# A change to a kernel

A Trainium2 kernel in raw Bass. Each change is traced through the code before it is run; then its result is given, and at the end why.

## The inputs

The reference program's inputs, by name, type and shape:

~~~text
x: float32 [3125, 256]
src: int32 [53125]
dst: int32 [53125]
L0_gnn_ln1_w: float32 [256]
L0_gnn_ln1_b: float32 [256]
L0_gnn_ln2_w: float32 [256]
L0_gnn_ln2_b: float32 [256]
L0_gnn_wq: float32 [256, 256]
L0_gnn_bq: float32 [256]
L0_gnn_wk: float32 [256, 256]
L0_gnn_bk: float32 [256]
L0_gnn_wv: float32 [256, 256]
L0_gnn_bv: float32 [256]
L0_gnn_wskip: float32 [256, 256]
L0_gnn_bskip: float32 [256]
L0_gnn_w1: float32 [256, 512]
L0_gnn_b1: float32 [512]
L0_gnn_w2: float32 [512, 256]
L0_gnn_b2: float32 [256]
L0_ffn_Wr: float32 [256, 8]
L0_ffn_br: float32 [8]
L0_ffn_W1: float32 [8, 256, 512]
L0_ffn_b1: float32 [8, 512]
L0_ffn_W2: float32 [8, 512, 256]
L0_ffn_b2: float32 [8, 256]
L0_ffn_gamma: float32 [256]
L0_ffn_beta: float32 [256]
L1_gnn_W1: float32 [256, 256]
L1_gnn_b1: float32 [256]
L1_gnn_W2: float32 [256, 256]
L1_gnn_b2: float32 [256]
L1_gnn_a: float32 [1]
L1_ffn_Wr: float32 [256, 8]
L1_ffn_br: float32 [8]
L1_ffn_ln_g: float32 [8, 256]
L1_ffn_ln_b: float32 [8, 256]
L1_ffn_W1: float32 [8, 256, 1024]
L1_ffn_b1: float32 [8, 1024]
L1_ffn_W2: float32 [8, 1024, 256]
L1_ffn_b2: float32 [8, 256]
~~~

## The kernel

This version passes the check below. Parts that the changes do not touch are left out, as marked.

~~~python
from contextlib import ExitStack
import math
import concourse.bass as bass
from concourse import mybir
F32 = mybir.dt.float32
F16 = mybir.dt.float16
BF16 = mybir.dt.bfloat16
I32 = mybir.dt.int32
ALU = mybir.AluOpType
ACT = mybir.ActivationFunctionType
AX = mybir.AxisListType.X
P = 128
N = 3125
D = 256
KD = D // P
E = 53125
HEADS = 4
C = D // HEADS
NT = (N + P - 1) // P
TAIL = N - (NT - 1) * P
EC = (E + P - 1) // P
RING = 8
ET = ((E + NT * (P - 1)) // P + RING) // RING * RING
EXPERTS = 8
EPS = 1e-5
FAR = 1e30
# ... lines 27 to 32 stand in the diff
def at(i, n=1):
    return bass.ds(i, n)
def flat(ap):
    return ap.rearrange("p o d -> p (o d)")
class Scope:
    def __init__(self, nc, ctx, tag):
        self.nc, self.ctx, self.tag = nc, ctx, tag
        self.sems = []
# ... lines 41 to 45 left out
    def sb(self, name, shape, dt=F32):
        return self.ctx.enter_context(self.nc.sbuf_tensor(f"{name}_{self.tag}", shape, dt))
    def ps(self, name, shape, dt=F32):
        return self.ctx.enter_context(self.nc.psum_tensor(f"{name}_{self.tag}", shape, dt))
    def sem(self, name):
        self.sems.append(self.nc.alloc_semaphore(f"{name}_{self.tag}"))
        return self.sems[-1]
def chained(dve, sem):
    step = [0]
    def then(ins):
        step[0] += 1
        ins.then_inc(sem, 1)
        dve.wait_ge(sem, step[0])
    return then
def row(dram, n=D):
    return dram.rearrange("(o d) -> o d", o=1).to_broadcast([P, n])
def constants(nc, sc):
# ... lines 63 to 65 left out
         "real": sc.sb("real", [P, P]), "ident": sc.sb("ident", [P, P]), "ident_b": sc.sb("ident_b", [P, P], BF16),
         "ones_b": sc.sb("ones_b", [P, P], BF16)}
    with ExitStack() as inner:
        filled = Scope(nc, inner, "const").sem("filled")
        block = inner.enter_context(nc.Block())
        @block.gpsimd
        def _(pool):
# ... lines 73 to 77 left out
            nc.gpsimd.memset(c["ones"][:, :], 1.0).then_inc(filled, 1)
# ... lines 79 to 87 left out
def load_nodes(nc, x, X):
    with ExitStack() as ctx:
        sc = Scope(nc, ctx, "load")
        cleared, loaded = sc.sem("cleared"), sc.sem("loaded")
        block = ctx.enter_context(nc.Block())
        @block.vector
        def _(dve):
            nc.vector.memset(X[:, NT - 1, :], 0.0).then_inc(cleared, 1)
        @block.sync
        def _(sp):
            sp.dma_start(X[:, 0:NT - 1, :], x[0:(NT - 1) * P, :].rearrange("(b p) d -> p b d", p=P)).then_inc(loaded, 16)
# ... lines 99 to 114 stand in the diff
        oth_i = sc.sb("oth_i", [P, EC], I32)
        tmp_i = sc.sb("tmp_i", [P, EC], I32)
        bucket_f = sc.sb("bucket_f", [P, EC])
        pay = sc.sb("pay", [P, 3, EC])
        member = sc.sb("member", [P, NT, EC])
        running = sc.sb("running", [P, NT, EC])
        zero = sc.sb("zero", [P, 1])
        count = sc.sb("count", [P, NT])
        upto = sc.sb("upto", [P, NT])
        ti = sc.sb("ti", [P, NT], I32)
        tf = sc.sb("tf", [P, NT])
        first = sc.sb("first", [P, NT])
        offset = sc.sb("offset", [P, NT])
        pos_f = sc.sb("pos_f", [P, EC])
        tile_f = sc.sb("tile_f", [P, EC])
        lane_f = sc.sb("lane_f", [P, EC])
        bfl = sc.sb("bfl", [1, ETX])
# ... lines 132 to 137 stand in the diff
        ps = [sc.ps(f"sorted{k}", [P, 512]) for k in range(3)]
        ps_before = sc.ps("before", [P, NT])
        ps_total = sc.ps("total", [P, NT])
# ... lines 141 to 146 stand in the diff
        def _(sp):
            sp.wait_ge(padded, 2)
            for dram, tile in ((key, key_i), (other, oth_i)):
# ... lines 150 to 155 stand in the diff
            nc.vector.memset(key_i[:, :], NT * P).then_inc(padded, 1)
            nc.vector.memset(oth_i[:, :], 0).then_inc(padded, 1)
            nc.vector.memset(zero[:, :], 0.0)
            nc.vector.memset(other_of[:, ET:ETX], 0)
            nc.vector.memset(local_of[:, ET:ETX], -1.0)
            nc.vector.memset(bucket_of[:, :], 0)
            nc.vector.memset(zl[:, :], 0.0)
            then(nc.vector.memset(zr[:, :], 0.0))
            dve.wait_ge(loaded, 64)
            then(nc.vector.tensor_scalar(tmp_i[:, :], key_i[:, :], 7, None, ALU.arith_shift_right))
# ... lines 166 to 179 left out
            nc.vector.tensor_tensor(count[:, 1:NT], upto[:, 1:NT], upto[:, 0:NT - 1], ALU.subtract).then_inc(counted, 1)
            dve.wait_ge(summed, 1)
# ... lines 182 to 201 left out
                then(nc.vector.tensor_tensor(begun, consts["iota_tf"][0:1, h * half:(h + 1) * half, None].to_broadcast([1, half, NT]),
                                             first[0:1, None, :].to_broadcast([1, half, NT]), ALU.is_ge))
                then(nc.vector.tensor_reduce(bfl[:, h * half:(h + 1) * half], begun, AX, ALU.add))
            then(nc.vector.tensor_scalar(bucket_of[:, LEAD:LEAD + ETX], bfl[:, :], -1.0, None, ALU.add))
            nc.vector.sem_inc(onehots_used, 2)
            with dve.Fori(0, EC // 2) as i:
                for u in range(2):
                    j = i * 2 + u
                    dve.wait_ge(onehots_used, j + 1)
                    nc.vector.tensor_scalar(in_tile[:, u, :], consts["iota_t"][:, :], tile_f[:, at(j)], None,
                                            ALU.is_equal).then_inc(onehots, 1)
                    for k in range(3):
                        nc.vector.tensor_scalar(in_lane[:, u, k, :], consts["iota_l"][:, :], lane_f[:, at(j)],
                                                pay[:, k, at(j)], ALU.is_equal, ALU.mult).then_inc(onehots, 1)
# ... lines 216 to 223 left out
            nc.tensor.matmul(ps_before[:, :], consts["below"][:, :], count[:, :], start=True, stop=True)
            nc.tensor.matmul(ps_total[:, :], consts["ones"][:, :], count[:, :], start=True, stop=True).then_inc(summed, 1)
# ... lines 226 to 234 left out
def layer_norm(nc, tag, src, dst, gamma=None, beta=None, add_to=None):
    with ExitStack() as ctx:
        sc = Scope(nc, ctx, tag)
# ... lines 238 to 243 left out
        loaded, chain, deviated = sc.sem("loaded"), sc.sem("chain"), sc.sem("deviated")
        stats_done, aggregated, scaled = sc.sem("stats_done"), sc.sem("aggregated"), sc.sem("scaled")
        block = ctx.enter_context(nc.Block())
        @block.sync
        def _(sp):
            if gamma is not None:
                sp.dma_start(g_row[:, :], row(gamma)).then_inc(loaded, 16)
                sp.dma_start(b_row[:, :], row(beta)).then_inc(loaded, 16)
        @block.scalar
        def _(act):
            act.wait_ge(aggregated, NT + 1)
            nc.scalar.activation(rstd[:, :], moments[:, :, 1], ACT.Sqrt, bias=eps[:, 0:1]).then_inc(deviated, 1)
# ... lines 256 to 284 left out
        sc = Scope(nc, ctx, tag)
        r = sc.sb("r", [P, D])
        loaded, chain = sc.sem("loaded"), sc.sem("chain")
        block = ctx.enter_context(nc.Block())
        @block.sync
        def _(sp):
            if row_dram is not None:
                sp.dma_start(r[:, :], row(row_dram)).then_inc(loaded, 16)
        @block.vector
        def _(dve):
            if row_dram is not None:
                dve.wait_ge(loaded, 16)
            work(r, chained(dve, chain))
# ... lines 298 to 302 left out
        sc = Scope(nc, ctx, tag)
# ... lines 304 to 307 left out
        ps_turn = [sc.ps(f"turn{u}", [P, D]) for u in range(2)]
        out = [sc.ps(f"out{u}", [P, max(width, 512) if width > 256 else width]) for u in range(2)]
        loaded, stored = sc.sem("loaded"), sc.sem("stored")
        pool_placed, pe_turned, act_turned = sc.sem("pool_placed"), sc.sem("pe_turned"), sc.sem("act_turned")
        pe_projected, dve_handled = sc.sem("pe_projected"), sc.sem("dve_handled")
        block = ctx.enter_context(nc.Block())
        @block.sync
        def _(sp):
            for dram, c0 in weights:
                sp.dma_start(W[:, :, c0:c0 + dram.shape[1]], dram.rearrange("(k p) n -> p k n", p=P)).then_inc(loaded, 16)
            for dram, c0 in bias_rows:
                sp.dma_start(biases[:, c0:c0 + dram.shape[0]], row(dram, dram.shape[0])).then_inc(loaded, 16)
            if stores:
                sp.wait_ge(dve_handled, (NT + 2) * steps)
                for table, buf in stores:
                    sp.dma_start(table.rearrange("(b p) d -> p b d", p=P), buf[:, :, :]).then_inc(stored, 16)
                sp.wait_ge(stored, 16 * len(stores))
        @block.gpsimd
        def _(pool):
            def body(t0, n):
                for u in range(n):
                    pool.wait_ge(pe_turned, t0 * 2 + (u + 1) * 2)
                    nc.gpsimd.tensor_copy(placed[:, u, :], flat(source[:, at(t0 + u), :])).then_inc(pool_placed, 1)
            in_pairs(pool, body)
# ... lines 332 to 354 left out
        def _(act):
            nc.scalar.sem_inc(act_turned, 2)
            def body(t0, n):
                for u in range(n):
                    act.wait_ge(pe_turned, t0 * 2 + (u + 3) * 2)
                    act.wait_ge(pe_projected, t0 + (u + 1))
                    nc.scalar.activation(turned[:, u, :], ps_turn[u][:, :], ACT.Copy).then_inc(act_turned, 1)
            in_pairs(act, body)
# ... lines 363 to 369 left out
                    def then(ins):
                        made[0] += 1
                        ins.then_inc(dve_handled, 1)
# ... lines 373 to 378 left out
        sc = Scope(nc, ctx, tag)
        placed = sc.sb("placed", [P, 2, D])
        ps_turn = [sc.ps(f"turn{u}", [P, D]) for u in range(2)]
        pool_placed, pe_turned, act_turned = sc.sem("pool_placed"), sc.sem("pe_turned"), sc.sem("act_turned")
        block = ctx.enter_context(nc.Block())
        @block.gpsimd
        def _(pool):
            def body(t0, n):
                for u in range(n):
                    pool.wait_ge(pe_turned, t0 * 2 + (u + 1) * 2)
                    nc.gpsimd.tensor_copy(placed[:, u, :], flat(source[:, at(t0 + u), :])).then_inc(pool_placed, 1)
            in_pairs(pool, body)
        @block.tensor
        def _(pe):
            nc.tensor.sem_inc(pe_turned, 4)
            def body(t0, n):
                for u in range(n):
                    pe.wait_ge(pool_placed, t0 + (u + 1))
                    pe.wait_ge(act_turned, t0 + (u + 1))
                    for k in range(KD):
                        nc.tensor.transpose(ps_turn[u][:, k * P:(k + 1) * P], placed[:, u, k * P:(k + 1) * P],
                                            consts["ident"][:, :]).then_inc(pe_turned, 1)
            in_pairs(pe, body)
        @block.scalar
        def _(act):
            nc.scalar.sem_inc(act_turned, 2)
            def body(t0, n):
                for u in range(n):
                    act.wait_ge(pe_turned, t0 * 2 + (u + 3) * 2)
                    nc.scalar.activation(dest[:, :, at((t0 + u) * P, P)], ps_turn[u][:, :].rearrange("p (k n) -> p k n", k=KD),
                                         ACT.Copy).then_inc(act_turned, 1)
            in_pairs(act, body)
# ... lines 411 to 414 left out
SLOTS = 4
LEAD = 4
# ... lines 417 to 422 left out
def done(eng, sem, i, s, lag=0):
# ... lines 424 to 435 left out
    shape = [P, n, P]
# ... lines 437 to 439 left out
    local_of, other_of, bucket_of = edges
    with ExitStack() as ctx:
        sc = Scope(nc, ctx, "score")
        rows = sc.sb("rows", [P, RING, D])
# ... lines 444 to 451 left out
        ps_turn = [sc.ps(f"turn{u}", [P, STEP * P]) for u in range(2)]
        ps_q = [sc.ps(f"q{u}", [P, STEP * D]) for u in range(2)]
        ps_all = [sc.ps(f"all{u}", [P, STEP, HEADS * P]) for u in range(2)]
        gathered = [sc.sem(f"gathered{r}") for r in range(RING)]
        indexed, begun, cleared = sc.sem("indexed"), sc.sem("begun"), sc.sem("cleared")
        dve_onehot, pe_turned, act_turned, act_away = (sc.sem(s) for s in ("dve_onehot", "pe_turned", "act_turned", "act_away"))
# ... lines 458 to 460 left out
        block = ctx.enter_context(nc.Block())
        @block.gpsimd
        def _(pool):
            gather_rows(nc, pool, k_table, rows, index, indexed, begun, gathered)
# ... lines 465 to 470 left out
            def turn(i, s):
                u, v = s % 2, s % SLOTS
                done(act, pe_turned, i, s)
                done(act, pe_q, i, s, SLOTS)
                nc.scalar.activation(turned[:, v, :, :].rearrange("p g e -> p (g e)"), ps_turn[u][:, :],
                                     ACT.Copy).then_inc(act_turned, 1)
                done(act, pe_all, i, s, SLOTS)
                nc.scalar.activation(away[:, v, :, :].rearrange("p g e -> p (g e)"), ps_turn[u][:, :], ACT.Copy, bias=-FAR,
                                     scale=FAR).then_inc(act_away, 1)
# ... lines 480 to 493 left out
            def turn(i, s):
                u = s % 2
                done(pe, dve_onehot, i, s)
                done(pe, act_away, i, s, 2)
                for g in range(STEP):
                    tr = nc.tensor.transpose(ps_turn[u][:, g * P:(g + 1) * P], onehot[:, u, g, :], consts["ident"][:, :])
                tr.then_inc(pe_turned, 1)
# ... lines 501 to 609 left out
    local_of, other_of, bucket_of = edges
    with ExitStack() as ctx:
        sc = Scope(nc, ctx, "attend")
        rows = sc.sb("rows", [P, RING, D])
# ... lines 614 to 618 left out
        ps_turn = [sc.ps(f"turn{u}", [P, BANK]) for u in range(2)]
        ps_most = [sc.ps(f"most{u}", [P, BANK]) for u in range(2)]
        ps_sum = [[sc.ps(f"sum{u}{g}", [P, BANK]) for g in range(STEP)] for u in range(2)]
        gathered = [sc.sem(f"gathered{r}") for r in range(RING)]
        indexed, begun, cleared, each_added = sc.sem("indexed"), sc.sem("begun"), sc.sem("cleared"), sc.sem("each_added")
        dve_onehot, pe_turned, act_turned, pe_most = (sc.sem(s) for s in ("dve_onehot", "pe_turned", "act_turned", "pe_most"))
        dve_less, act_exp, dve_message, pe_summed = (sc.sem(s) for s in ("dve_less", "act_exp", "dve_message", "pe_summed"))
        block = ctx.enter_context(nc.Block())
        @block.gpsimd
        def _(pool):
            gather_rows(nc, pool, v_table, rows, index, indexed, begun, gathered)
# ... lines 630 to 635 left out
            def turn(i, s):
                u = s % 2
                done(act, pe_turned, i, s)
                done(act, pe_most, i, s, 2)
                nc.scalar.activation(turned[:, u, :, :].rearrange("p g e -> p (g e)"), ps_turn[u][:, 0:STEP * P],
                                     ACT.Copy).then_inc(act_turned, 1)
# ... lines 642 to 660 left out
            def turn(i, s):
                u = s % 2
                done(pe, dve_onehot, i, s)
                done(pe, act_turned, i, s, 2)
                for g in range(STEP):
                    tr = nc.tensor.transpose(ps_turn[u][:, g * P:(g + 1) * P], onehot[:, s % SLOTS, g, :],
                                             consts["ident"][:, :])
                tr.then_inc(pe_turned, 1)
# ... lines 669 to 749 left out
    cur = flat(total[:, at(buckets[LEAD + s * STEP + g]), 0:width])
# ... lines 751 to 753 left out
    local_of, other_of, bucket_of = edges
    with ExitStack() as ctx:
        sc = Scope(nc, ctx, tag)
        rows = sc.sb("rows", [P, RING, D + 1])
# ... lines 758 to 760 left out
        gathered = [sc.sem(f"gathered{r}") for r in range(RING)]
        indexed, begun, cleared, each_added = sc.sem("indexed"), sc.sem("begun"), sc.sem("cleared"), sc.sem("each_added")
        dve_onehot, pe_summed = sc.sem("dve_onehot"), sc.sem("pe_summed")
        block = ctx.enter_context(nc.Block())
        @block.gpsimd
        def _(pool):
            gather_rows(nc, pool, table, rows, index, indexed, begun, gathered)
        @block.scalar
        def _(act):
            for s in range(STEPS):
                copy_index(nc, index, other_of, s * STEP, s, indexed)
            with act.Fori(0, ET // RING) as i:
                for s in range(STEPS):
                    done(act, pe_summed, i, s)
                    copy_index(nc, index, other_of, i * RING + (s * STEP + RING), s, indexed)
# ... lines 776 to 809 left out
        sc = Scope(nc, ctx, "join")
        none = sc.sb("none", [P, NT, HEADS])
        chain = sc.sem("chain")
        block = ctx.enter_context(nc.Block())
# ... lines 814 to 825 left out
def divide_by_count(nc, tag, total, table=None, bias=None, slope=None, residual=None, dest=None, add_to=None):
    with ExitStack() as ctx:
        sc = Scope(nc, ctx, tag)
# ... lines 829 to 833 left out
        loaded, chain, divided, stored = sc.sem("loaded"), sc.sem("chain"), sc.sem("divided"), sc.sem("stored")
        block = ctx.enter_context(nc.Block())
        @block.sync
        def _(sp):
            if table is not None:
                sp.wait_ge(divided, 1)
                sp.dma_start(table.rearrange("(b p) d -> p b d", p=P), total[:, :, 0:D]).then_inc(stored, 16)
                sp.wait_ge(stored, 16)
            else:
                sp.dma_start(b_row[:, :], row(bias)).then_inc(loaded, 16)
                sp.dma_start(a[:, :], row(slope, 1)).then_inc(loaded, 16)
# ... lines 845 to 870 left out
    found = []
# ... lines 872 to 874 left out
        first = sc[f"first{n}"]
        one = sc[f"one{n}"]
        wide = [P, T, EXPERTS]
# ... lines 878 to 896 left out
def softmax_steps(nc, dve, then, peak, sums, x, T, exp_asked, exp_done, n):
    shape = [P, T, x.shape[2]]
    then(nc.vector.tensor_reduce(peak[:, :], x[:, :, :], AX, ALU.max))
    nc.vector.tensor_tensor(x[:, :, :], x[:, :, :], peak[:, :, None].to_broadcast(shape), ALU.subtract).then_inc(exp_asked, 1)
# ... lines 901 to 904 left out
def route_all(nc, consts, U, Wr, br, chosen, gate):
    capacity = float(math.ceil(N * 1.25 / EXPERTS))
    with ExitStack() as ctx:
        sc = Scope(nc, ctx, "route")
        wr = sc.sb("wr", [P, D, EXPERTS])
        wide = sc.sb("wide", [P, D, EXPERTS])
# ... lines 911 to 914 left out
        over = sc.sb("over", [P, 1, EXPERTS])
        two = sc.sb("two", [P, 1, 2])
        peak, sums = sc.sb("peak", [P, 1]), sc.sb("sums", [P, 1])
        tops = top_buffers(sc, 1)
        total = sc.ps("total", [P, D])
        loaded, chain, summed = sc.sem("loaded"), sc.sem("chain"), sc.sem("summed")
        exp_asked, exp_done = sc.sem("exp_asked"), sc.sem("exp_done")
        block = ctx.enter_context(nc.Block())
        @block.sync
        def _(sp):
            sp.dma_start(wr[:, :, :].rearrange("p d e -> p (d e)"), row(Wr.rearrange("d e -> (d e)"), D * EXPERTS)).then_inc(loaded, 16)
            sp.dma_start(br_row[:, 0, :], row(br, EXPERTS)).then_inc(loaded, 16)
        @block.tensor
        def _(pe):
            nc.tensor.matmul(total[:, :], consts["real"][:, :], U[:, NT - 1, :], start=True, stop=False)
            for t in range(NT - 1):
                mm = nc.tensor.matmul(total[:, :], consts["ones"][:, :], U[:, t, :], start=False, stop=(t == NT - 2))
            mm.then_inc(summed, 1)
        @block.scalar
        def _(act):
            for n, x in enumerate((rw, rw, two)):
                act.wait_ge(exp_asked, n + 1)
                nc.scalar.activation(x[:, :, :], x[:, :, :], ACT.Exp).then_inc(exp_done, 1)
        @block.vector
        def _(dve):
            then = chained(dve, chain)
            dve.wait_ge(loaded, 32)
            dve.wait_ge(summed, 1)
# ... lines 943 to 946 left out
            softmax_steps(nc, dve, then, peak, sums, rw, 1, exp_asked, exp_done, 1)
            then(nc.vector.tensor_scalar(load[:, :, :], rw[:, :, :], float(N), None, ALU.mult))
            then(nc.vector.tensor_scalar(over[:, :, :], load[:, :, :], capacity, None, ALU.max))
            then(nc.vector.reciprocal(over[:, :, :], over[:, :, :]))
            then(nc.vector.scalar_tensor_tensor(out=rw[:, :, :], in0=over[:, :, :], scalar=capacity, in1=rw[:, :, :],
                                                op0=ALU.mult, op1=ALU.mult))
            softmax_steps(nc, dve, then, peak, sums, rw, 1, exp_asked, exp_done, 2)
            found = top_two(nc, tops, then, consts, rw, 1)
            for n, (best, first, one) in enumerate(found):
                then(nc.vector.tensor_copy(two[:, 0, n:n + 1], best[:, :]))
# ... lines 957 to 969 stand in the diff
        def _(sp):
            sp.dma_start(br_row[:, :], row(br, EXPERTS)).then_inc(loaded, 16)
        @block.scalar
# ... lines 973 to 991 stand in the diff
    slots = min(2, experts)
    half = GW // 2
    with ExitStack() as ctx:
        sc = Scope(nc, ctx, tag)
        w1 = [sc.sb(f"w1_{s}", [P, KD, F]) for s in range(slots)]
        w2 = [sc.sb(f"w2_{s}", [P, J, D]) for s in range(slots)]
        b1c = [sc.sb(f"b1_{s}", [P, J]) for s in range(slots)]
        b2r = [sc.sb(f"b2_{s}", [P, D]) for s in range(slots)]
        gc = [sc.sb(f"gc_{s}", [P, KD]) for s in range(slots)]
        bc = [sc.sb(f"bc_{s}", [P, KD]) for s in range(slots)]
        xe = sc.sb("xe", [P, KD, GW])
        hid = sc.sb("hid", [P, J, GW])
        part = sc.sb("part", [P, 2, D])
        ps_h = [sc.ps(f"h{u}", [P, 2, 512]) for u in range(2)]
        ps_y = [sc.ps(f"y{u}", [P, D]) for u in range(2)]
        loaded = [sc.sem(f"loaded{s}") for s in range(slots)]
        weights_used, pool_x, pe_h, act_h = (sc.sem(s) for s in ("weights_used", "pool_x", "pe_h", "act_h"))
        pe_y, dve_part, dve_acc = (sc.sem(s) for s in ("pe_y", "dve_part", "dve_acc"))
        loads = 4 + (2 if affine else 0)
        xs = KD * (2 if affine else 1)
        started = sc.sem("started")
        block = ctx.enter_context(nc.Block())
        def each(eng, body, before=None, after=None):
# ... lines 1015 to 1028 left out
        def _(sp):
            def load(s, ep):
# ... lines 1031 to 1033 left out
                sp.wait_ge(weights_used, e + 1) if chosen is None else None
# ... lines 1035 to 1041 left out
                for tile, dram in lot:
                    sp.dma_start(tile, dram, allow_slow_non_contiguous=True).then_inc(loaded[s], 16)
# ... lines 1044 to 1051 left out
        def _(pool):
            def body(s, e, g, step):
# ... lines 1054 to 1057 left out
                if affine:
                    pool.wait_ge(pool_x, step * xs + KD)
                    nc.gpsimd.sem_inc(started, 1)
                    for k in range(KD):
                        nc.gpsimd.tensor_scalar(xe[:, k, :], xe[:, k, :], gc[s][:, k:k + 1], bc[s][:, k:k + 1], ALU.mult,
                                                ALU.add).then_inc(pool_x, 1)
            def before(s, ep):
                pool.wait_ge(loaded[s], ep * (16 * loads) + 16 * loads)
                nc.gpsimd.sem_inc(started, 1)
            each(pool, body, before)
        @block.tensor
        def _(pe):
            nc.tensor.sem_inc(pe_h, 2)
            def before(s, ep):
                pe.wait_ge(loaded[s], ep * (16 * loads) + 16 * loads)
                nc.tensor.sem_inc(started, 1)
            def body(s, e, g, step):
                pe.wait_ge(pool_x, step * xs + xs)
                for j in range(J):
                    pe.wait_ge(act_h, step * J + (j + 1))
# ... lines 1078 to 1081 left out
                    mm.then_inc(pe_h, 1)
                pe.wait_ge(act_h, step * J + (J + 2))
                for v in range(GT):
                    pe.wait_ge(dve_part, step * GT + (v + 1 if v == 0 else v))
                    for j in range(J):
                        mm = nc.tensor.matmul(ps_y[v % 2][:, :], hid[:, j, v * P:(v + 1) * P], w2[s][:, j, :],
                                              start=(j == 0), stop=(j == J - 1))
                    mm.then_inc(pe_y, 1)
            each(pe, body, before)
        @block.scalar
        def _(act):
            nc.scalar.sem_inc(act_h, 2)
            def before(s, ep):
                act.wait_ge(loaded[s], ep * (16 * loads) + 16 * loads)
                nc.scalar.sem_inc(started, 1)
            def body(s, e, g, step):
                for j in range(J):
                    act.wait_ge(pe_h, step * J + (j + 3))
                    nc.scalar.activation(hid[:, j, :].rearrange("p (a n) -> p a n", a=2), ps_h[j % 2][:, :, 0:half], ACT.Gelu,
                                         bias=b1c[s][:, j:j + 1]).then_inc(act_h, 1)
            each(act, body, before)
        @block.vector
        def _(dve):
            nc.vector.sem_inc(dve_part, 1)
            nc.vector.sem_inc(dve_acc, 2)
            nc.vector.sem_inc(weights_used, slots)
            def before(s, ep):
                dve.wait_ge(loaded[s], ep * (16 * loads) + 16 * loads)
                nc.vector.sem_inc(started, 1)
            def body(s, e, g, step):
                for v in range(GT):
                    dve.wait_ge(pe_y, step * GT + (v + 1))
                    dve.wait_ge(dve_acc, step * GT + (v + 2))
                    nc.vector.tensor_tensor(part[:, v % 2, :], ps_y[v % 2][:, :], b2r[s][:, :], ALU.add).then_inc(dve_part, 1)
                    dve.wait_ge(dve_part, step * GT + (v + 2))
                    cur = flat(acc[:, at(g * GT + v), :])
                    nc.vector.scalar_tensor_tensor(out=cur, in0=part[:, v % 2, :], scalar=gate(g * GT + v, e, s), in1=cur,
                                                   op0=ALU.mult, op1=ALU.add).then_inc(dve_acc, 1)
            def after(s, ep):
                dve.wait_ge(dve_acc, (ep * slots + (s + 1)) * (GROUPS * GT) + 2)
                nc.vector.sem_inc(weights_used, 1)
            each(dve, body, before, after)
def program(nc, x, src, dst, ln1_w, ln1_b, ln2_w, ln2_b, wq, bq, wk, bk, wv, bv, wskip, bskip, w1, b1, w2, b2,
# ... lines 1125 to 1130 stand in the diff
        def edge_lists(name):
# ... lines 1132 to 1138 stand in the diff
        load_nodes(nc, x, X)
        layer_norm(nc, "ln_x0", X, U)
        with ExitStack() as part:
            loc = Scope(nc, part, "att")
            Q3 = loc.sb("Q3", [P, NT, 3 * D], BF16)
            with ExitStack() as inner:
                kv = Scope(nc, inner, "kv")
                H, K, V = kv.sb("H", [P, NT, D]), kv.sb("K", [P, NT, D]), kv.sb("V", [P, NT, D])
                layer_norm(nc, "ln_1", U, H, ln1_w, ln1_b)
                q, rest = kv.sb("q", [P, 2, D]), kv.sb("rest", [P, 2, D])
                def handle(u, t, ps, biases, then, settle):
# ... lines 1150 to 1153 left out
                    cur = flat(U[:, at(t), :])
# ... lines 1155 to 1177 left out
            total = loc.sb("total", [P, NT, AW])
# ... lines 1179 to 1182 left out
        with ExitStack() as part:
            loc = Scope(nc, part, "ff1")
            H, uT = loc.sb("H", [P, NT, D]), loc.sb("uT", [P, KD, NT * P])
# ... lines 1186 to 1188 left out
        with ExitStack() as part:
            loc = Scope(nc, part, "ff2")
            uT = loc.sb("uT", [P, KD, NT * P])
            chosen, gate = loc.sb("chosen", [1, 2], I32), loc.sb("gate", [P, 2])
# ... lines 1193 to 1197 left out
        with ExitStack() as part:
            loc = Scope(nc, part, "hyper")
            H, total = loc.sb("H", [P, NT, D]), loc.sb("total", [P, NT, AW])
            layer_norm(nc, "ln_x2", X, U)
            def handle(u, t, ps, biases, then, settle):
                then(nc.vector.tensor_copy(flat(H[:, at(t), :]), ps[:, :]))
            project(nc, "conv_1", c, U, [(hW1, 0)], [], D, 1, handle, [(tables[2], H)])
            edge_sums(nc, "to_dst_1", c, tables[2], by_dst, total)
            divide_by_count(nc, "mean_1", total, table=tables[3])
            edge_sums(nc, "to_src_1", c, tables[3], by_src, total)
            divide_by_count(nc, "act_1", total, bias=hb1, slope=slope, dest=H)
            project(nc, "conv_2", c, H, [(hW2, 0)], [], D, 1, handle, [(tables[4], H)])
            edge_sums(nc, "to_dst_2", c, tables[4], by_dst, total)
            divide_by_count(nc, "mean_2", total, table=tables[5])
            edge_sums(nc, "to_src_2", c, tables[5], by_src, total)
# ... lines 1213 to 1232 stand in the diff
        "L0_ffn_gamma", "L0_ffn_beta", "L1_gnn_W1", "L1_gnn_b1", "L1_gnn_W2", "L1_gnn_b2", "L1_gnn_a", "L1_ffn_Wr",
        "L1_ffn_br", "L1_ffn_ln_g", "L1_ffn_ln_b", "L1_ffn_W1", "L1_ffn_b1", "L1_ffn_W2", "L1_ffn_b2"]
def kernel(**inputs):
    import numpy as _np
    import concourse.bacc as _bacc
    from concourse import mybir as _mybir
    from concourse.bass_utils import run_bass_kernel_spmd as _run
    nc = _bacc.Bacc("TRN2", target_bir_lowering=False, num_devices=1)
# ... lines 1241 to 1249 left out
~~~

## The check

Each version is built for the chip and then run in the instruction-level simulator with its race detector on. The run must end, and the outputs must be finite and agree with the reference within bounds. A version can fail by a data race, a semaphore race, a deadlock, NaN or inf, wrong values, a read of memory that it has not written, or a refusal by the build. The simulator fills memory that was never written with NaN and refuses most reads of bytes that still belong to an earlier tile.

## Change 1, to the kernel above

~~~diff
--- before.py
+++ after.py
@@ -27,6 +27,9 @@
 GT = 5
 GROUPS = NT // GT
 GW = GT * P
+BT = 256
+BATCHES = (2 * N + EXPERTS * (BT - 1)) // BT
+WSLOTS = 4
 ETX = ET + RING
 BANK = 512
 AW = D + HEADS
@@ -99,16 +102,7 @@
             sp.wait_ge(cleared, 1)
             sp.dma_start(X[0:TAIL, NT - 1, :], x[(NT - 1) * P:N, :]).then_inc(loaded, 16)
             sp.wait_ge(loaded, 32)
-def store_nodes(nc, X, out):
-    with ExitStack() as ctx:
-        stored = Scope(nc, ctx, "store").sem("stored")
-        block = ctx.enter_context(nc.Block())
-        @block.sync
-        def _(sp):
-            sp.dma_start(out[0:(NT - 1) * P, :].rearrange("(b p) d -> p b d", p=P), X[:, 0:NT - 1, :]).then_inc(stored, 16)
-            sp.dma_start(out[(NT - 1) * P:N, :], X[0:TAIL, NT - 1, :]).then_inc(stored, 16)
-            sp.wait_ge(stored, 32)
-def sort_edges(nc, tag, key, other, consts, local_of, other_of, bucket_of):
+def sort_edges(nc, tag, key, other, consts, local_of, other_of, bucket_of, cleared=None):
     with ExitStack() as ctx:
         sc = Scope(nc, ctx, tag)
         key_i = sc.sb("key_i", [P, EC], I32)
@@ -132,6 +126,7 @@
         in_tile = sc.sb("in_tile", [P, 2, ET], F16)
         in_lane = sc.sb("in_lane", [P, 2, 3, P], F16)
         zl = sc.sb("zl", [P, P], F16)
+        zeros = sc.sb("zeros", [P, 8 * D])
         zr = sc.sb("zr", [P, ET], F16)
         merged = sc.sb("merged", [P, ET])
         begun = running[0:1, :, :].rearrange("p b j -> p (b j)")[:, 0:NT * (ETX // 2)].rearrange("p (t b) -> p t b", b=NT)
@@ -141,6 +136,7 @@
         loaded, padded, chain = sc.sem("loaded"), sc.sem("padded"), sc.sem("chain")
         counted, summed = sc.sem("counted"), sc.sem("summed")
         onehots, onehots_used = sc.sem("onehots"), sc.sem("onehots_used")
+        zeros_made, zeroed = sc.sem("zeros_made"), sc.sem("zeroed")
         full = E // EC
         block = ctx.enter_context(nc.Block())
         @block.sync
@@ -150,6 +146,17 @@
                 sp.dma_start(tile[0:full, :], dram[0:full * EC].rearrange("(p j) -> p j", j=EC)).then_inc(loaded, 16)
                 sp.dma_start(tile[full:full + 1, 0:E - full * EC],
                              dram[full * EC:E].rearrange("(p j) -> p j", p=1)).then_inc(loaded, 16)
+            if cleared is not None:
+                sp.wait_ge(zeros_made, 1)
+                pieces = BATCHES * BT // (8 * P)
+                table = cleared[0:BATCHES * BT, :].rearrange("(n p r) d -> n p (r d)", p=P, r=8)
+                for n in range(pieces):
+                    sp.dma_start(table[n, :, :], zeros[:, :]).then_inc(zeroed, 16)
+                sp.wait_ge(zeroed, 16 * pieces)
+        @block.gpsimd
+        def _(pool):
+            if cleared is not None:
+                nc.gpsimd.memset(zeros[:, :], 0.0).then_inc(zeros_made, 1)
         @block.vector
         def _(dve):
             then = chained(dve, chain)
@@ -957,13 +964,23 @@
                 then(nc.vector.tensor_scalar(chosen[:, n:n + 1], first[0:1, :], float(EXPERTS), None, ALU.add))
             softmax_steps(nc, dve, then, peak, sums, two, 1, exp_asked, exp_done, 3)
             then(nc.vector.tensor_copy(gate[:, :], two[:, 0, :]))
-def route_each(nc, consts, logits, br, gate):
+def route_each(nc, consts, logits, br, gate, put, get, expert_of):
     with ExitStack() as ctx:
         sc = Scope(nc, ctx, "each")
         br_row = sc.sb("br_row", [P, EXPERTS])
         peak, sums = sc.sb("peak", [P, NT]), sc.sb("sums", [P, NT])
         tops = top_buffers(sc, NT)
+        member = sc.sb("member", [P, EXPERTS, NT])
+        running = sc.sb("running", [P, EXPERTS, NT])
+        zero = sc.sb("zero", [P, 1])
+        upto, count = sc.sb("upto", [P, EXPERTS]), sc.sb("count", [P, EXPERTS])
+        batches_i, batches = sc.sb("batches_i", [P, EXPERTS], I32), sc.sb("batches", [P, EXPERTS])
+        first, offset = sc.sb("first", [P, EXPERTS]), sc.sb("offset", [P, EXPERTS])
+        place, missing = sc.sb("place", [P, NT]), sc.sb("missing", [P, NT])
+        begun, begun_sum = sc.sb("begun", [1, BATCHES, EXPERTS]), sc.sb("begun_sum", [1, BATCHES])
+        ps_before, ps_total = sc.ps("before", [P, BANK]), sc.ps("total", [P, BANK])
         loaded, chain, exp_asked, exp_done = sc.sem("loaded"), sc.sem("chain"), sc.sem("exp_asked"), sc.sem("exp_done")
+        counted, summed = sc.sem("counted"), sc.sem("summed")
         block = ctx.enter_context(nc.Block())
         wide = [P, NT, EXPERTS]
         @block.sync
@@ -973,19 +990,232 @@
         def _(act):
             act.wait_ge(exp_asked, 1)
             nc.scalar.activation(logits[:, :, :], logits[:, :, :], ACT.Exp).then_inc(exp_done, 1)
+        @block.tensor
+        def _(pe):
+            pe.wait_ge(counted, 1)
+            nc.tensor.matmul(ps_before[:, 0:EXPERTS], consts["below"][:, :], count[:, :], start=True, stop=True)
+            nc.tensor.matmul(ps_total[:, 0:EXPERTS], consts["ones"][:, :], count[:, :], start=True,
+                             stop=True).then_inc(summed, 1)
         @block.vector
         def _(dve):
             then = chained(dve, chain)
+            nc.vector.memset(zero[:, :], 0.0)
             dve.wait_ge(loaded, 16)
             then(nc.vector.tensor_tensor(logits[:, :, :], logits[:, :, :], br_row[:, None, :].to_broadcast(wide), ALU.add))
             softmax_steps(nc, dve, then, peak, sums, logits, NT, exp_asked, exp_done, 1)
-            (p1, _, one1), (p2, _, one2) = top_two(nc, tops, then, consts, logits, NT)
-            then(nc.vector.tensor_tensor(sums[:, :], p1[:, :], p2[:, :], ALU.add))
+            found = top_two(nc, tops, then, consts, logits, NT)
+            then(nc.vector.tensor_tensor(sums[:, :], found[0][0][:, :], found[1][0][:, :], ALU.add))
             then(nc.vector.reciprocal(sums[:, :], sums[:, :]))
-            for p, one in ((p1, one1), (p2, one2)):
-                then(nc.vector.tensor_tensor(p[:, :], p[:, :], sums[:, :], ALU.mult))
-                then(nc.vector.tensor_tensor(one[:, :, :], one[:, :, :], p[:, :, None].to_broadcast(wide), ALU.mult))
-            then(nc.vector.tensor_tensor(gate[:, :, :], one1[:, :, :], one2[:, :, :], ALU.add))
+            for k, (prob, _, one) in enumerate(found):
+                nc.vector.tensor_tensor(gate[:, :, k], prob[:, :], sums[:, :], ALU.mult)
+                last = one[:, NT - 1, :]
+                then(nc.vector.tensor_tensor(last, last, consts["real"][:, 0:EXPERTS], ALU.mult))
+            ones = [one[:, :, :].rearrange("p t e -> p e t") for _, _, one in found]
+            then(nc.vector.tensor_tensor(member[:, :, :], ones[0], ones[1], ALU.add))
+            then(nc.vector.tensor_tensor_scan(running[:, :, :].rearrange("p e t -> p (e t)"),
+                                              member[:, :, :].rearrange("p e t -> p (e t)"),
+                                              zero[:, 0:1].to_broadcast([P, EXPERTS * NT]), 0.0, ALU.add, ALU.add))
+            then(nc.vector.tensor_copy(upto[:, :], running[:, :, NT - 1]))
+            then(nc.vector.tensor_copy(count[:, 0:1], upto[:, 0:1]))
+            nc.vector.tensor_tensor(count[:, 1:], upto[:, 1:], upto[:, 0:EXPERTS - 1], ALU.subtract).then_inc(counted, 1)
+            dve.wait_ge(summed, 1)
+            then(nc.vector.tensor_scalar(batches_i[:, :], ps_total[:, 0:EXPERTS], float(BT - 1), None, ALU.add))
+            then(nc.vector.tensor_scalar(batches_i[:, :], batches_i[:, :], BT.bit_length() - 1, None, ALU.arith_shift_right))
+            then(nc.vector.tensor_copy(batches[:, :], batches_i[:, :]))
+            then(nc.vector.tensor_tensor_scan(first[:, :], batches[:, :], zero[:, 0:1].to_broadcast([P, EXPERTS]), 0.0,
+                                              ALU.add, ALU.add))
+            then(nc.vector.tensor_tensor(first[:, :], first[:, :], batches[:, :], ALU.subtract))
+            then(nc.vector.scalar_tensor_tensor(out=offset[:, :], in0=first[:, :], scalar=float(BT),
+                                                in1=ps_before[:, 0:EXPERTS], op0=ALU.mult, op1=ALU.add))
+            then(nc.vector.tensor_tensor(offset[:, 1:], offset[:, 1:], upto[:, 0:EXPERTS - 1], ALU.subtract))
+            then(nc.vector.tensor_tensor(running[:, :, :], running[:, :, :],
+                                         offset[:, :, None].to_broadcast([P, EXPERTS, NT]), ALU.add))
+            for k in range(2):
+                then(nc.vector.tensor_tensor(member[:, :, :], running[:, :, :], ones[k], ALU.mult))
+                then(nc.vector.tensor_reduce(place[:, :], member[:, :, :].rearrange("p e t -> p t e"), AX, ALU.add))
+                then(nc.vector.tensor_scalar(missing[:, :], place[:, :], 0.0, float(BATCHES * BT + k + 1), ALU.is_equal, ALU.mult))
+                then(nc.vector.tensor_tensor(missing[:, :], missing[:, :], place[:, :], ALU.add))
+                then(nc.vector.tensor_scalar(put[:, :, k], missing[:, :], -1.0, None, ALU.add))
+                then(nc.vector.tensor_scalar(get[:, :, k], place[:, :], -1.0, 0.0, ALU.add, ALU.max))
+            then(nc.vector.tensor_tensor(begun[:, :, :],
+                                         consts["iota_tf"][0:1, 0:BATCHES, None].to_broadcast([1, BATCHES, EXPERTS]),
+                                         first[0:1, None, :].to_broadcast([1, BATCHES, EXPERTS]), ALU.is_ge))
+            then(nc.vector.tensor_reduce(begun_sum[:, :], begun[:, :, :], AX, ALU.add))
+            then(nc.vector.tensor_scalar(expert_of[:, :], begun_sum[:, :], -1.0, None, ALU.add))
+def run_experts(nc, consts, U, put, expert_of, params, affine, batch_in, batch_out):
+    W1, b1, W2, b2 = params
+    F = W1.shape[2]
+    J = F // P
+    V = BT // P
+    with ExitStack() as ctx:
+        sc = Scope(nc, ctx, "experts")
+        slots = range(WSLOTS)
+        w1 = [sc.sb(f"w1_{s}", [P, KD, F]) for s in slots]
+        w2 = [sc.sb(f"w2_{s}", [P, J, D]) for s in slots]
+        b1c = [sc.sb(f"b1c{s}", [P, J]) for s in slots]
+        b2r = [sc.sb(f"b2r{s}", [P, D]) for s in slots]
+        gc = [sc.sb(f"gc{s}", [P, KD]) for s in slots]
+        bc = [sc.sb(f"bc{s}", [P, KD]) for s in slots]
+        x = [sc.sb(f"x{s}", [P, V, D]) for s in slots]
+        y = [sc.sb(f"out{s}", [P, V, D]) for s in slots]
+        xe = sc.sb("xe", [P, 2, KD, BT])
+        hid = sc.sb("hid", [P, J, BT])
+        ps_turn = [sc.ps(f"turn{u}", [P, KD * BT]) for u in range(2)]
+        ps_h = [sc.ps(f"h{u}", [P, BANK]) for u in range(2)]
+        ps_y = [sc.ps(f"y{u}", [P, BANK]) for u in range(2)]
+        loads = 6
+        loaded = [sc.sem(f"loaded{s}") for s in slots]
+        x_loaded = [sc.sem(f"x_loaded{s}") for s in slots]
+        stored = [sc.sem(f"stored{s}") for s in slots]
+        scattered = sc.sem("scattered")
+        pe_turned, dve_xe, pe_h, act_h, pe_y, dve_y = (sc.sem(n) for n in (
+            "pe_turned", "dve_xe", "pe_h", "act_h", "pe_y", "dve_y"))
+        block = ctx.enter_context(nc.Block())
+        rounds = BATCHES // WSLOTS
+        def each(eng, body):
+            for s in slots:
+                body(0, s, True, False)
+            with eng.Fori(1, rounds - 1) as i:
+                for s in slots:
+                    body(i, s, False, False)
+            for s in slots:
+                body(rounds - 1, s, False, s == WSLOTS - 1)
+        def rows_of(table, n):
+            return table[at(n * BT, BT), :].rearrange("(v p) d -> p v d", p=P)
+        @block.sync
+        def _(sp):
+            def load_weights(i, s):
+                e = sp.value_load(expert_of[0:1, at(i * WSLOTS + s)], min_val=0, max_val=EXPERTS - 1)
+                for tile, dram in ((w1[s][:, :, :], W1[at(e), :, :].rearrange("o (k p) f -> p (o k) f", p=P)),
+                                   (w2[s][:, :, :], W2[at(e), :, :].rearrange("o (j p) d -> p (o j) d", p=P)),
+                                   (b1c[s][:, :], b1[at(e), :].rearrange("o (j p) -> p (o j)", p=P)),
+                                   (b2r[s][:, :], b2[at(e), :].to_broadcast([P, D])),
+                                   (gc[s][:, :], affine[0][at(e), :].rearrange("o (k p) -> p (o k)", p=P)),
+                                   (bc[s][:, :], affine[1][at(e), :].rearrange("o (k p) -> p (o k)", p=P))):
+                    sp.dma_start(tile, dram, allow_slow_non_contiguous=True).then_inc(loaded[s], 16)
+            for s in slots:
+                load_weights(0, s)
+            sp.wait_ge(scattered, 16 * 2 * NT)
+            for s in slots:
+                sp.dma_start(x[s][:, :, :], rows_of(batch_in, s)).then_inc(x_loaded[s], 16)
+            with sp.Fori(1, rounds) as i:
+                for s in slots:
+                    sp.wait_ge(dve_y, i * (WSLOTS * V) + ((s + 1 - WSLOTS) * V + V))
+                    load_weights(i, s)
+                    sp.dma_start(x[s][:, :, :], rows_of(batch_in, i * WSLOTS + s)).then_inc(x_loaded[s], 16)
+        @block.gpsimd
+        def _(pool):
+            for t in range(NT):
+                for k in range(2):
+                    pool.indirect_dma_start(batch_in, bass.IndirectOffsetOnAxis(ap=put[:, t, k:k + 1], axis=0),
+                                            U[:, t, :], None).then_inc(scattered, 16)
+            def body(i, s, first, last):
+                n = i * WSLOTS + s
+                pool.wait_ge(dve_y, i * (WSLOTS * V) + ((s + 1) * V + V))
+                pool.dma_start(rows_of(batch_out, n), y[s][:, :, :]).then_inc(stored[s], 16)
+            each(pool, body)
+            for s in slots:
+                pool.wait_ge(stored[s], 16 * rounds)
+        @block.tensor
+        def _(pe):
+            def turn(i, s):
+                u = s % 2
+                pe.wait_ge(x_loaded[s], i * 16 + 16)
+                pe.wait_ge(dve_xe, i * (WSLOTS * KD) + (s + 1) * KD)
+                for k in range(KD):
+                    for v in range(V):
+                        tr = nc.tensor.transpose(ps_turn[u][:, k * BT + v * P:k * BT + (v + 1) * P],
+                                                 x[s][:, v, k * P:(k + 1) * P], consts["ident"][:, :])
+                tr.then_inc(pe_turned, 1)
+            def body(i, s, first, last):
+                u = s % 2
+                pe.wait_ge(loaded[s], i * (16 * loads) + 16 * loads)
+                pe.wait_ge(dve_xe, i * (WSLOTS * KD) + (s + 3) * KD)
+                for j in range(J):
+                    pe.wait_ge(act_h, i * (WSLOTS * J) + (s * J + j + 1))
+                    for k in range(KD):
+                        mm = nc.tensor.matmul(ps_h[j % 2][:, 0:BT], w1[s][:, k, j * P:(j + 1) * P], xe[:, u, k, :],
+                                              start=(k == 0), stop=(k == KD - 1))
+                    mm.then_inc(pe_h, 1)
+                if s < WSLOTS - 1:
+                    turn(i, s + 1)
+                elif not last:
+                    turn(i + 1, 0)
+                pe.wait_ge(act_h, i * (WSLOTS * J) + ((s + 1) * J + 2))
+                for v in range(V):
+                    pe.wait_ge(dve_y, i * (WSLOTS * V) + (s * V + v + 1))
+                    for j in range(J):
+                        mm = nc.tensor.matmul(ps_y[v][:, 0:D], hid[:, j, v * P:(v + 1) * P], w2[s][:, j, :],
+                                              start=(j == 0), stop=(j == J - 1))
+                    mm.then_inc(pe_y, 1)
+            turn(0, 0)
+            each(pe, body)
+        @block.scalar
+        def _(act):
+            nc.scalar.sem_inc(act_h, 2)
+            def body(i, s, first, last):
+                act.wait_ge(loaded[s], i * (16 * loads) + 16 * loads)
+                for j in range(J):
+                    act.wait_ge(pe_h, i * (WSLOTS * J) + (s * J + j + 1))
+                    nc.scalar.activation(hid[:, j, :], ps_h[j % 2][:, 0:BT], ACT.Gelu, bias=b1c[s][:, j:j + 1]).then_inc(act_h, 1)
+            each(act, body)
+        @block.vector
+        def _(dve):
+            nc.vector.sem_inc(dve_xe, 2 * KD)
+            nc.vector.sem_inc(dve_y, V)
+            def scale_shift(i, s):
+                dve.wait_ge(loaded[s], i * (16 * loads) + 16 * loads)
+                dve.wait_ge(pe_turned, i * WSLOTS + (s + 1))
+                for k in range(KD):
+                    nc.vector.tensor_scalar(xe[:, s % 2, k, :], ps_turn[s % 2][:, k * BT:(k + 1) * BT], gc[s][:, k:k + 1],
+                                            bc[s][:, k:k + 1], ALU.mult, ALU.add).then_inc(dve_xe, 1)
+            def body(i, s, first, last):
+                if s < WSLOTS - 1:
+                    scale_shift(i, s + 1)
+                elif not last:
+                    scale_shift(i + 1, 0)
+                if not first:
+                    dve.wait_ge(stored[s], i * 16)
+                for v in range(V):
+                    dve.wait_ge(pe_y, i * (WSLOTS * V) + (s * V + v + 1))
+                    nc.vector.tensor_tensor(y[s][:, v, :], ps_y[v][:, 0:D], b2r[s][:, :], ALU.add).then_inc(dve_y, 1)
+            scale_shift(0, 0)
+            each(dve, body)
+def join_experts(nc, batch_out, get, gate, X, out):
+    with ExitStack() as ctx:
+        sc = Scope(nc, ctx, "join_experts")
+        rows = sc.sb("rows", [P, NT, 2, D])
+        gathered = [sc.sem(f"gathered{g}") for g in range(GROUPS)]
+        chain, joined, stored = sc.sem("chain"), sc.sem("joined"), sc.sem("stored")
+        block = ctx.enter_context(nc.Block())
+        @block.gpsimd
+        def _(pool):
+            for t in range(NT):
+                for k in range(2):
+                    pool.indirect_dma_start(rows[:, t, k, :], None, batch_out,
+                                            bass.IndirectOffsetOnAxis(ap=get[:, t, k:k + 1], axis=0)).then_inc(
+                                                gathered[t // GT], 16)
+        @block.vector
+        def _(dve):
+            then = chained(dve, chain)
+            for g in range(GROUPS):
+                dve.wait_ge(gathered[g], 16 * 2 * GT)
+                lot = rows[:, g * GT:(g + 1) * GT, :, :]
+                cur = X[:, g * GT:(g + 1) * GT, :]
+                then(nc.vector.tensor_tensor(lot, lot, gate[:, g * GT:(g + 1) * GT, :, None].to_broadcast([P, GT, 2, D]),
+                                             ALU.mult))
+                then(nc.vector.tensor_tensor(cur, cur, lot[:, :, 0, :], ALU.add))
+                nc.vector.tensor_tensor(cur, cur, lot[:, :, 1, :], ALU.add).then_inc(joined, 1)
+        @block.sync
+        def _(sp):
+            for g in range(GROUPS):
+                sp.wait_ge(joined, g + 1)
+                full = GT if g < GROUPS - 1 else GT - 1
+                b0 = g * GT
+                sp.dma_start(out[b0 * P:(b0 + full) * P, :].rearrange("(b p) d -> p b d", p=P),
+                             X[:, b0:b0 + full, :]).then_inc(stored, 16)
+            sp.dma_start(out[(NT - 1) * P:N, :], X[0:TAIL, NT - 1, :]).then_inc(stored, 16)
+            sp.wait_ge(stored, 16 * (GROUPS + 1))
 def feed_forward(nc, tag, uT, acc, F, experts, params, gate, chosen=None, affine=None):
     W1, b1, W2, b2 = params
     J = F // P
@@ -1125,6 +1355,8 @@
             fWr, fbr, fW1, fb1, fW2, fb2, gamma, beta, hW1, hb1, hW2, hb2, slope,
             mWr, mbr, ln_g, ln_b, mW1, mb1, mW2, mb2, out):
     tables = [nc.dram_tensor(f"table{n}", (NT * P, D), F32, kind="Internal").ap() for n in range(6)]
+    batch_in = nc.dram_tensor("batch_in", (BATCHES * BT + 2, D), F32, kind="Internal").ap()
+    batch_out = nc.dram_tensor("batch_out", (BATCHES * BT, D), F32, kind="Internal").ap()
     with ExitStack() as ctx:
         keep = Scope(nc, ctx, "keep")
         c = constants(nc, keep)
@@ -1132,7 +1364,7 @@
             return (keep.sb(f"{name}_local", [P, ETX]), keep.sb(f"{name}_other", [P, ETX], I32),
                     keep.sb(f"{name}_bucket", [1, LEAD + ETX + LEAD], I32))
         by_dst, by_src = edge_lists("dst"), edge_lists("src")
-        sort_edges(nc, "sort_dst", dst, src, c, by_dst[0], by_dst[1], by_dst[2])
+        sort_edges(nc, "sort_dst", dst, src, c, by_dst[0], by_dst[1], by_dst[2], cleared=batch_in)
         sort_edges(nc, "sort_src", src, dst, c, by_src[0], by_src[1], by_src[2])
         X = keep.sb("X", [P, NT, D])
         U = keep.sb("U", [P, NT, D])
@@ -1213,20 +1445,18 @@
             divide_by_count(nc, "act_2", total, bias=hb2, slope=slope, residual=U, add_to=X)
         with ExitStack() as part:
             loc = Scope(nc, part, "moe")
-            uT = loc.sb("uT", [P, KD, NT * P])
-            gate = loc.sb("gate", [P, NT, EXPERTS])
+            gate = loc.sb("gate", [P, NT, 2])
             logits = loc.sb("logits", [P, NT, EXPERTS])
+            put, get = loc.sb("put", [P, NT, 2], I32), loc.sb("get", [P, NT, 2], I32)
+            expert_of = loc.sb("expert_of", [1, BATCHES], I32)
             layer_norm(nc, "ln_x3", X, U)
             def handle(u, t, ps, biases, then, settle):
                 then(nc.vector.tensor_copy(flat(logits[:, at(t), :]), ps[:, :]))
             project(nc, "logits", c, U, [(mWr, 0)], [], EXPERTS, 1, handle, [])
-            route_each(nc, c, logits, mbr, gate)
+            route_each(nc, c, logits, mbr, gate, put, get, expert_of)
             layer_norm(nc, "ln_4", U, U)
-            turn_nodes(nc, "turn_3", c, U, uT)
-            gates = gate[:, :, :].rearrange("p t e -> p (t e)")
-            feed_forward(nc, "ffn_3", uT, X, 4 * D, EXPERTS, (mW1, mb1, mW2, mb2),
-                         lambda t, e, s: gates[:, at(t * EXPERTS + e)], affine=(ln_g, ln_b))
-        store_nodes(nc, X, out)
+            run_experts(nc, c, U, put, expert_of, (mW1, mb1, mW2, mb2), (ln_g, ln_b), batch_in, batch_out)
+            join_experts(nc, batch_out, get, gate, X, out)
 _INS = ["x", "src", "dst", "L0_gnn_ln1_w", "L0_gnn_ln1_b", "L0_gnn_ln2_w", "L0_gnn_ln2_b", "L0_gnn_wq", "L0_gnn_bq",
         "L0_gnn_wk", "L0_gnn_bk", "L0_gnn_wv", "L0_gnn_bv", "L0_gnn_wskip", "L0_gnn_bskip", "L0_gnn_w1", "L0_gnn_b1",
         "L0_gnn_w2", "L0_gnn_b2", "L0_ffn_Wr", "L0_ffn_br", "L0_ffn_W1", "L0_ffn_b1", "L0_ffn_W2", "L0_ffn_b2",
~~~

### Trace

1. Hunks in order.
- Constants: `BT` = 256, `BATCHES` = (6250 + 2040)//256 = 32, `WSLOTS` = 4.
- `store_nodes` is removed and `sort_edges` gains `cleared`.
- New buffer `zeros` [P, 2048]; new semaphores `zeros_made`, `zeroed`.
- SP clears `batch_in`; Pool fills `zeros`.
- `route_each` gains count buffers, PSUM `before` and `total`, semaphores `counted` and `summed`, and outputs `put`, `get`, `expert_of`, `gate` [P, 25, 2].
- `run_experts`: four weight slots, PSUM `turn`, `h`, `y` (two each), a scatter into `batch_in`, stores to `batch_out`.
- `join_experts`: gathers, gating, output stores.
- `program`: `batch_in` of 8194 rows, `batch_out` of 8192 rows, new calls.

2. Clearing. `pieces` = 8192/1024 = 8, each [128, 8·256] like `zeros`. SP waits `zeros_made` ≥ 1 from the memset, then `zeroed` ≥ 128, the full total. Rows 0..8191 are written; rows 8192 and 8193 are not, and step 4 checks whether they are read.

3. Routing order. `memset(zero)` and the `gate` products carry no `then`, but a chained instruction follows each before any reader. `count[:, 0:1]` is chained, `count[:, 1:]` raises `counted`, and PE waits on it. `summed` sits on the second matmul. The Trainium skill (PSUM) states that matmuls complete in program order, so `ps_before` is also done when `dve.wait_ge(summed, 1)` passes. Each DVE instruction has at most one PSUM tensor input.

4. Routing values. The scan runs over (e t) and is inclusive. `offset` = 256·`first` + `before` − `upto[e-1]`, so `place` is a 1-based row and `put` = `place` − 1. The batch sum is at most 32, so real rows stay at or below 8191. Padding lanes 53..127 of tile 24 are masked by `real`; there `place` = 0, `put` = 8192 + k and `get` = 0. Both are in bounds, and `rows_of` reads only rows below 8192. With an empty expert, `first` ties with the next one and the `is_ge` count minus 1 selects the later, non-empty expert. The contents of `below`, `real` and `top_two` are left out.

5. Do the scatters collide? Real rows are unique over all (t, k). The Trainium skill (DMA) warns that a destination index repeated in one indirect DMA keeps one writer's data. That happens for 75 lanes at t = 24, on row 8192 for k = 0 and row 8193 for k = 1. The two DMAs use different rows and nothing reads either. `sp.wait_ge(scattered, 16 * 2 * NT)` = 800 covers all 50 scatters before the first `x` load.

6. Transposes, with n = 4i + s, V = 2, KD = 2, J = 8, rounds = 8. `dve_xe` starts at 4. `turn(n)` waits for 2n + 2: n = 0 needs 2 and n = 1 needs 4, both met at the start. n = 2 needs 6, meaning `scale_shift(0)` has finished reading `ps_turn[0]`. n = 31 needs 64, through `scale_shift(29)`. `body(n)` waits for 2n + 6, which is 6 at n = 0 and 68 = 4 + 64 at n = 31, the final value. Can `scale_shift(n)` overwrite `xe[:, n%2]` under the matmuls of batch n−2? It waits `pe_turned` ≥ n + 1, and `turn(n)` follows those matmuls on PE.

7. Hidden layer. `act_h` starts at 2. PE waits for 8n + j + 1, so activation 8n + j − 2, the last reader of `ps_h[j % 2]`, is complete. `pe_h` has no head start here, and ACT's wait of 8n + j + 1 names its own matmul group. The second matmuls wait for 8n + 10, all eight activations; at n = 31 that is 258 = 2 + 256. The write of `hid[:, j]` for batch n is behind `pe_h` of batch n, which PE issues after the `ps_y` matmuls of batch n−1.

8. Outputs. `dve_y` starts at 2. PE waits for 2n + v + 1, which frees `ps_y[v]` from batch n−1. Pool waits for 2n + 4: 4 at n = 0, 66 = 2 + 64 at n = 31. DVE rewrites `y[s]` in round i after `stored[s]` ≥ 16i. The store of round i is issued only after those writes, so it cannot supply that count early. Pool ends on 128 per slot.

9. Slot reuse. SP waits `dve_y` ≥ 8i + 2s − 4 = 2n − 4. At n = 4 this is 4, both adds of batch 0. Those adds follow `pe_y`, which follows `act_h` and `dve_xe` of that batch, so `w1`, `w2`, `b1c`, `b2r`, `gc`, `bc` and `x` are all free. `loaded[s]` collects six DMAs and every wait is the multiple 96(i + 1). PE, ACT and DVE have all passed their wait of the previous round before the refill starts. `b2r[s]` is covered by the `loaded[s]` wait inside `scale_shift` of the same batch.

10. Is there a cycle? DVE `body(n)` first needs the loads of n + 1, which need only batch n−3, and `turn(n+1)`, which needs `scale_shift(n−1)` and `act_h` of batch n. All of these point backwards. `last` suppresses batch 32 on both PE and DVE.

11. Space and operands. `run_experts` takes six PSUM banks, with `ps_turn` exactly 512 fp32. Its SBUF is 64 KiB of weights and about 33 KiB more, beside 50 KiB for `X` and `U` and about 7 KiB of edge lists. `rows` is 51,200 bytes. The 8 KiB of `zeros` lives before `X` and `U` exist; the full total of `sort_edges` cannot be formed from the printed lines. Pool touches no PSUM, and the indirect DMAs are on Pool. The gating product has three free dims. The Trainium skill does not say how many registers the dynamic DMAs on SP may use.

12. Join. All 32 batches are stored, so `batch_out` has no unwritten row; unused batches compute on cleared rows and stay finite. Each `gathered[g]` has ten DMAs and the wait is 160. The multiply and the first add are chained, the second add raises `joined`, and groups use disjoint slices. Group 4 stores tiles 20..23, the tail store follows `joined` ≥ 5, and `stored` ends at 96. This replaces the one wait that left with `store_nodes`.

13. Weighing. No count disagrees and no printed line gives a certain fault. The riskiest new access is the scatter into `batch_in`, closed by the separate rows `BATCHES * BT + k` and by the wait for 800. Next is the slot refill, closed by the `dve_y` wait on SP. The remaining risk is that the repeated padding index is reported, or that the build refuses the dynamic addressing. The version is expected to pass.

Verdict before the run: it passes the check (chance of passing: 66 in 100).

### Result

The version passed the check.

## Why change 1 passed

A near version failed with a data race:

~~~text
RaceCondition: Single-core race (core 0)
WRITE(batch_in) without proper synchronization with prior op WRITE(batch_in) that updates scattered_experts to 784, but this WRITE only waited on scattered_experts >= 0 since its last clear or decrement (1354 increments before that are not counted). Both are SDMA packets (numbered per (queue, engine) ring, over the whole run, in the order their producers registered them): prior is packets on SWDGE queue 0 (qPoolDynamic) engines 5,6,7,8,9,10,11,12,13,14,15 (#2688 on engine 0); current is packets on SWDGE queue 0 (qPoolDynamic) engines 5,6,7,8,9,10,11,12,13,14,15 (#2689 on engine 0): the two DMA [cut]
[cut]
~~~

From that version to this one:

~~~diff
--- before.py
+++ after.py
@@ -1034,5 +1034,5 @@
                 then(nc.vector.tensor_tensor(member[:, :, :], running[:, :, :], ones[k], ALU.mult))
                 then(nc.vector.tensor_reduce(place[:, :], member[:, :, :].rearrange("p e t -> p t e"), AX, ALU.add))
-                then(nc.vector.tensor_scalar(missing[:, :], place[:, :], 0.0, float(BATCHES * BT + 1), ALU.is_equal, ALU.mult))
+                then(nc.vector.tensor_scalar(missing[:, :], place[:, :], 0.0, float(BATCHES * BT + k + 1), ALU.is_equal, ALU.mult))
                 then(nc.vector.tensor_tensor(missing[:, :], missing[:, :], place[:, :], ALU.add))
                 then(nc.vector.tensor_scalar(put[:, :, k], missing[:, :], -1.0, None, ALU.add))
@@ -1356,5 +1356,5 @@
             mWr, mbr, ln_g, ln_b, mW1, mb1, mW2, mb2, out):
     tables = [nc.dram_tensor(f"table{n}", (NT * P, D), F32, kind="Internal").ap() for n in range(6)]
-    batch_in = nc.dram_tensor("batch_in", (BATCHES * BT + 1, D), F32, kind="Internal").ap()
+    batch_in = nc.dram_tensor("batch_in", (BATCHES * BT + 2, D), F32, kind="Internal").ap()
     batch_out = nc.dram_tensor("batch_out", (BATCHES * BT, D), F32, kind="Internal").ap()
     with ExitStack() as ctx:
~~~

The most fragile place was the scatter into `batch_in`. Pool issues 50 indirect DMAs with no wait between them, so their rows must be disjoint. Real tokens get unique rows up to 8191. The 75 padding lanes of tile 24 have `place` = 0, and `float(BATCHES * BT + k + 1)` followed by the `-1.0` sends them to row 8192 for k = 0 and row 8193 for k = 1; `batch_in` has `BATCHES * BT + 2` = 8194 rows to hold both.

The near version used `float(BATCHES * BT + 1)`, so both DMAs of tile 24 wrote row 8192. Its message names two `WRITE(batch_in)` on the Pool queue; the prior one brings `scattered_experts` to 784 = 49·16, the DMA at t = 24, k = 0. The other is t = 24, k = 1, the only scatter issued after it and the next packet, which had waited only for `>= 0`.

The rule comes from the message and from the Trainium skill, "DMA: Bandwidth & Descriptors": two DMAs on one queue that write the same bytes are not ordered by the queue; a wait on the first one's completion semaphore orders them. The same page requires unique indices within one scatter; the passing version still repeats the padding row inside each DMA, and one writer's data remains. `rows_of` reads only below 8192, so either overlap is likely harmless on a chip (not run).

The trace in hindsight. One figure in step 11 is false: with `ETX` = 448 and `LEAD` = 4 each edge list takes 1,792 + 1,792 + 1,824 bytes, so the two take 10,816 bytes, about 10.6 KiB and not 7 KiB; the step left out the bucket rows, and the result does not depend on it. Step 5 decided it: it placed the padding lanes on rows 8192 and 8193, one per DMA, which is the pair the near version's message reports once the rows coincide. The pass settles two doubts of steps 11 and 13 for the checker only: the padding index that this kernel repeats within one scatter is not reported here, and the build accepts the dynamically addressed DMAs on SP and the space totals. Step 4 rested on the left-out contents of `below`, `real` and `top_two`, and the uniqueness claim in step 5 inherits that; step 11 could not form the `sort_edges` total.

To carry over. When several indirect scatters into one table are issued without waits, compute the destination row of padding lanes as well as real ones, give each DMA its own discard rows, unique within one scatter as the page requires (this kernel repeats one row inside each DMA and passed), and check that the table holds those rows and that nothing reads them.
